# A change to a kernel

A Trainium2 kernel in raw Bass. Each change is traced through the code before it is run; then its result is given, and at the end why.

## The inputs

The reference program's inputs, by name, type and shape:

~~~text
x: float32 [128, 768]
src: int32 [2176]
dst: int32 [2176]
edge_attr_256: float32 [2176, 256]
L0_gnn_Wn: float32 [768, 768]
L0_gnn_bn: float32 [768]
L0_gnn_We: float32 [768, 256]
L0_gnn_be: float32 [768]
L0_gnn_W1: float32 [3, 768, 1536]
L0_gnn_b1: float32 [3, 768]
L0_gnn_ln_g: float32 [3, 768]
L0_gnn_ln_b: float32 [3, 768]
L0_gnn_W2: float32 [3, 768, 768]
L0_gnn_b2: float32 [3, 768]
L0_gnn_Wqkv: float32 [2304, 768]
L0_gnn_bqkv: float32 [2304]
L0_gnn_Wo: float32 [768, 768]
L0_gnn_bo: float32 [768]
L1_gnn_W: float32 [64, 64]
L1_gnn_attn_l: float32 [1, 12, 64]
L1_gnn_attn_r: float32 [1, 12, 64]
L1_gnn_W_res: float32 [64, 64]
L2_gnn_W1: float32 [768, 768]
L2_gnn_att_src1: float32 [768]
L2_gnn_att_dst1: float32 [768]
L2_gnn_b1: float32 [768]
L2_gnn_W2: float32 [768, 768]
L2_gnn_att_src2: float32 [768]
L2_gnn_att_dst2: float32 [768]
L2_gnn_b2: float32 [768]
L3_gnn_W1: float32 [768, 1024]
L3_gnn_a_src1: float32 [4, 256]
L3_gnn_a_dst1: float32 [4, 256]
L3_gnn_b1: float32 [1024]
L3_gnn_g1: float32 [1024]
L3_gnn_be1: float32 [1024]
L3_gnn_Wr1: float32 [768, 1024]
L3_gnn_br1: float32 [1024]
L3_gnn_W2: float32 [1024, 768]
L3_gnn_a_src2: float32 [1, 768]
L3_gnn_a_dst2: float32 [1, 768]
L3_gnn_b2: float32 [768]
L3_gnn_g2: float32 [768]
L3_gnn_be2: float32 [768]
L3_gnn_Wr2: float32 [1024, 768]
L3_gnn_br2: float32 [768]
~~~

## The kernel

This version passes the check below. Parts that the changes do not touch are left out, as marked.

~~~python
import concourse.bass as bass
from concourse import mybir
from contextlib import ExitStack
F32 = mybir.dt.float32
BF16 = mybir.dt.bfloat16
I32 = mybir.dt.int32
ALU = mybir.AluOpType
ACT = mybir.ActivationFunctionType
AX = mybir.AxisListType
P = 128
D = 768
DE = 256
E = 2176
EC = E // P
KC = D // P
HALF = D // 2
HC = 3
LAYERS = 3
H0, DH = 8, 96
H1, O1 = 12, 64
H3, O3 = 4, 256
D3 = H3 * O3
K3 = D3 // P
# ... lines 24 to 26 left out
UNIT = 1536
REGION = 9
RING = 2 * REGION
U_WN, U_WE, U_LAYER, U_Q, U_K, U_V, U_WO, U_C1, U_C2 = 0, 3, 9, 36, 39, 42, 45, 48, 51
U_G1, U_R1, U_G2, U_R2, U_END = 54, 58, 62, 66, 70
PRELUDE = 4
EDGE_CUTS = [0, EC // 2, EC]
def unit_index(u):
# ... lines 35 to 41 stand in the diff
ROW_COLS = [n // P for n in ROW_LEN]
ROW_AT = {}
for _g, _rows in enumerate(ROWS):
    _at = 0
    for _name, _n in _rows:
        ROW_AT[_name] = (_g, _at)
# ... lines 48 to 56 stand in the diff
    with ctx:
        def sb(name, shape, dt=F32):
            return ctx.enter_context(nc.sbuf_tensor(name, shape, dt))
        sems = {}
        def sem(name):
            if name not in sems:
                sems[name] = ctx.enter_context(nc.semaphore(name))
            return sems[name]
        ring = sb("ring", [P, RING * UNIT])
# ... lines 66 to 68 left out
        cols = sb("cols", [P, COLS])
        lncol = sb("lncol", [P, 2 * KC])
        ident = sb("ident", [P, P])
# ... lines 72 to 84 left out
        edge_sum = sb("edge_sum", [P, DE])
        edge_sumT = sb("edge_sumT", [P, 2, P])
        x = sb("x", [P, D])
        nodes = sb("nodes", [P, D])
        actT = sb("actT", [P, KC, P])
# ... lines 90 to 100 stand in the diff
        mhalf = sb("mhalf", [P, 1])
# ... lines 102 to 110 stand in the diff
        wlr = sb("wlr", [P, 2 * H1])
        RG = 2 * H1 * P + 4 * D + 4 * H0 * P - D
        region = sb("region", [P, RG])
        def part(at, n):
            return region[:, at:at + n]
        dst_hot = part(0, EC * P).rearrange("p (k n) -> p k n", k=EC)
        src_edge = part(EC * P, EC * (P + DE)).rearrange("p (k n) -> p k n", k=EC)
# ... lines 118 to 120 left out
        assert TAIL + 2 * sum(ROW_COLS) + 3 * P <= RG
        junk = [nodes[:, 0:HALF], nodes[:, HALF:D]]
        w_l = part(0, H1 * P).rearrange("p (h n) -> p h n", h=H1)
        w_r = part(H1 * P, H1 * P).rearrange("p (h n) -> p h n", h=H1)
        A0 = 2 * H1 * P
        q_nat, k_nat, v_nat = (part(A0 + i * D, D) for i in range(3))
        qT, kT, prob, probT = (part(A0 + 3 * D + i * H0 * P, H0 * P).rearrange("p (h n) -> p h n", h=H0)
# ... lines 128 to 140 stand in the diff
        block = ctx.enter_context(nc.Block())
        @block.sync
        def _(sp):
            def load(row, region_at, j):
                sp.dma_start(ring[:, bass.ds(region_at + j * UNIT, UNIT)],
                             stream_in[bass.ds(row, 1), :, :].rearrange("o p n -> (o p) n")
                             ).then_inc(sem(f"weights{j}_in"), 16)
            def load_edges(i):
                k = slice(EDGE_CUTS[i], EDGE_CUTS[i + 1])
                sp.dma_start(src_edge[:, k, P:P + DE], edge_in[:, k, :]).then_inc(sem(f"edges{i}_in"), 16)
            def load_vectors(name):
                at, n = ATT_AT[name]
                sp.dma_start(att[name], att_in[:, at:at + n].partition_broadcast(P)).then_inc(sem(name + "_att_in"), 16)
            sp.dma_start(x[:, :], x_in).then_inc(sem("x_in"), 16)
            sp.dma_start(edge_idx[:, EC:2 * EC], dst_in).then_inc(sem("dst_in"), 16)
            sp.dma_start(edge_idx[:, 0:EC], src_in).then_inc(sem("src_in"), 16)
            load(0, 0, 0)
            sp.dma_start(rows_f, rows_in).then_inc(sem("rows_in"), 16)
            load_edges(0)
            load(1, 0, 1)
            sp.wait_ge(sem("row_parts"), 1)
            at = col = 0
# ... lines 163 to 170 left out
            sp.wait_ge(sem("row_scratch"), 96)
# ... lines 172 to 174 left out
            load(3, 0, 3)
            sp.dma_start(cols[:, :], cols_in).then_inc(sem("cols_in"), 16)
            sp.dma_start(blka[:, :], blka_in).then_inc(sem("blka_in"), 16)
            sp.dma_start(blk[:, :], blk_in).then_inc(sem("blk_in"), 16)
            for j in range(REGION):
# ... lines 180 to 185 stand in the diff
                elif j == 3:
                    sp.wait_ge(sem("edge_proj"), 1)
                sp.wait_ge(sem(f"weights{j}_in"), 32 if j < PRELUDE else 16)
                load(PRELUDE + REGION + j, 0, j)
            with sp.Fori(0, LAYERS) as l:
                for j in range(REGION):
                    if j < 6:
                        sp.wait_ge(sem("hidden_proj"), 2 * l + 1 + j // 3)
                        sp.nop(nofuse=True)
                    else:
                        sp.wait_ge(sem("update_proj"), 2 * l + 1 + (1 if j > 6 else 0))
                        sp.nop(nofuse=True)
# ... lines 198 to 204 stand in the diff
                    sp.wait_ge(sem(["q_proj", "k_proj", "v_proj"][j // 3]), 1 if j % 3 == 0 else 2)
                elif j < 3:
                    sp.wait_ge(sem("out_proj"), 1 if j % 3 == 0 else 2)
                elif j < 6:
                    sp.wait_ge(sem("c1_proj"), 1 if j % 3 == 0 else 2)
                    sp.wait_ge(sem("c1_watt"), 1)
                else:
                    sp.wait_ge(sem("c2_proj"), 1)
# ... lines 213 to 228 stand in the diff
                             ).then_inc(sem("out_stored"), 16)
            sp.wait_ge(sem("out_stored"), 32)
        @block.gpsimd
        def _(pool):
            pool.iota(iota_i[:, 0:P], [[1, P]], base=0, channel_multiplier=-1).then_inc(sem("iotas"), 1)
            pool.iota(iota_i[:, P:2 * P], [[1, P]], base=0, channel_multiplier=0).then_inc(sem("iotas"), 1)
            pool.memset(onesf[:, :], 1.0).then_inc(sem("constants"), 1)
            pool.memset(ones3[:, :], 1.0).then_inc(sem("constants"), 1)
            pool.memset(mhalf[:, :], -0.5).then_inc(sem("mhalf"), 1)
            pool.memset(bd[:, :], 0.0).then_inc(sem("bd_zero"), 1)
            pool.wait_ge(sem("mhalf"), 1)
# ... lines 240 to 245 stand in the diff
        @block.tensor
        def _(pe):
            def arrived(u, j):
                pe.wait_ge(sem(f"weights{j}_in"), 16 * (u // REGION + (1 if j < PRELUDE else 0)))
            def add_row(dst, name, at, n, start=False, stop=True):
                g, off = ROW_AT[name]
                b = ROW_BASE[g]
                return pe.matmul(dst[:, 0:n], ones3[b:b + 3, :], row3[b:b + 3, bass.ds(at + off, n)],
                                 start=start, stop=stop)
            def products(u0, bank_, lhsT, chunks, half, w, ks, ready=None, stop=False):
                for k in ks:
                    b = (half * chunks + k) * w
                    u = u0 + b // UNIT
                    if b % UNIT == 0 or k == ks[0]:
                        arrived(u, u % REGION)
                    if ready is not None:
                        ready(k)
                    o = (u % RING) * UNIT + b % UNIT
                    mm = pe.matmul(bank_[:, 0:w], lhsT[:, k, :], ring[:, o:o + w],
                                   start=(k == 0), stop=(stop and k == chunks - 1))
                return mm
            def project(u0, banks, lhsT, chunks, done, row=None, at=0, more=None, w=HALF, ready=None):
                for half in range(2):
                    mm = products(u0, banks[half], lhsT, chunks, half, w, range(chunks),
                                  ready if half == 0 else None, stop=row is None)
                    if row is not None:
                        mm = add_row(banks[half], row, at + half * w, w)
                    mm.then_inc(sem(done), 1)
                    if more is not None:
                        more(half)
            def halves_of_actT(n):
                def ready(k):
                    if k % HC == 0:
                        pe.wait_ge(sem("actT"), n + k // HC)
# ... lines 280 to 293 left out
            pe.wait_ge(sem("ident"), 1)
# ... lines 295 to 324 left out
            pe.wait_ge(sem("edge_term"), 1)
            pe.wait_ge(sem("wlr"), 1)
            with pe.Fori(0, LAYERS) as l:
# ... lines 328 to 330 left out
                for half in range(2):
                    pe.wait_ge(sem("nodes"), 2 * l + half + 1)
                    for c in range(HC):
                        cc = half * HC + c
                        mm = pe.transpose(T[half][:, c * P:(c + 1) * P], nodes[:, cc * P:(cc + 1) * P], ident[:, :])
                    mm.then_inc(sem("actT_psum"), 1)
                    for c in range(HC):
                        cc = half * HC + c
# ... lines 339 to 344 left out
                            pe.wait_ge(sem("actT"), 2 * l + 3 + k // HC)
                        if k == KC or k == KC + HC:
                            pe.wait_ge(sem("aggT"), 2 * l + 1 + (k - KC) // HC)
# ... lines 348 to 373 left out
            for half in range(2):
                pe.wait_ge(sem("nodes"), 2 * LAYERS + half + 1)
                for c in range(HC):
                    cc = half * HC + c
                    mm = pe.transpose(T[half][:, c * P:(c + 1) * P], nodes[:, cc * P:(cc + 1) * P], ident[:, :])
                mm.then_inc(sem("actT_psum"), 1)
# ... lines 380 to 413 left out
            for half in range(2):
                pe.wait_ge(sem("attended"), half + 1)
                for c in range(HC):
                    cc = half * HC + c
                    mm = pe.transpose(G[half][:, c * P:(c + 1) * P], norm[:, cc * P:(cc + 1) * P], ident[:, :])
                mm.then_inc(sem("attnT_psum"), 1)
            project(U_WO, A[2:4], hidT, KC, "out_proj", "bo", 0,
                    ready=lambda k: pe.wait_ge(sem("attnT"), k // HC + 1) if k % HC == 0 else None)
            def x_transposes(n):
                for half in range(2):
                    pe.wait_ge(sem("x_ready"), 2 * n + half + 1)
                    for c in range(HC):
                        cc = half * HC + c
                        mm = pe.transpose(T[half][:, c * P:(c + 1) * P], x[:, cc * P:(cc + 1) * P], ident[:, :])
                    mm.then_inc(sem("actT_psum"), 1)
            x_transposes(0)
            pe.wait_ge(sem("actT"), 2 * LAYERS + 6)
            pe.wait_ge(sem("bd"), 4)
            pe.wait_ge(sem("masks"), 2)
            pe.wait_ge(sem("w_lr"), 4)
# ... lines 434 to 442 left out
                mm.then_inc(sem("b1_logits"), 1)
# ... lines 444 to 457 left out
                mm.then_inc(sem("b1_alphaT_psum"), 1)
# ... lines 459 to 464 left out
                    mm.then_inc(sem("b1_agg"), 1)
            def terms(bank_, lhsT, chunks, heads, name):
                pe.wait_ge(sem(name + "_watt"), 1)
                for k in range(chunks):
                    mm = pe.matmul(bank_[:, 0:2 * heads], lhsT[:, k, :], watt[name][:, k, :],
                                   start=(k == 0), stop=(k == chunks - 1))
                mm.then_inc(sem("conv_terms"), 1)
            def logits(eb, heads, name):
                pe.wait_ge(sem("conv_diag"), CONV[name] + 1)
                pe.matmul(eb[:, 0:heads * P], identb[:, :], mask2[:, 0:heads, :].rearrange("p h n -> p (h n)"),
                          start=True, stop=False)
                pe.matmul(eb[:, 0:heads * P], onesf[:, :], diag4[:, 0:heads, :].rearrange("p h n -> p (h n)"),
                          start=False, stop=True).then_inc(sem("conv_logits"), 1)
            def alpha_transposes(ab, heads, name):
                pe.wait_ge(sem("conv_alpha"), CONV[name] + 1)
                for h in range(heads):
                    mm = pe.transpose(ab[:, h * P:(h + 1) * P], e4[:, h, :], ident[:, :])
                mm.then_inc(sem("conv_alphaT_psum"), 1)
            def convolve(u0, banks, lhsT, heads, name, w, ready):
                for half in range(2):
                    mm = products(u0, banks[half], lhsT, KC, half, w, range(KC), ready if half == 0 else None,
                                  stop=True)
                    mm.then_inc(sem(name + "_proj"), 1)
                    if half == 0:
                        logits(G[0], heads, name)
                alpha_transposes(G[1], heads, name)
                pe.wait_ge(sem("conv_alphaT"), CONV[name] + 1)
            x_transposes(1)
            pe.wait_ge(sem("actT"), 2 * LAYERS + 8)
            terms(G[0], actT, KC, 1, "c1")
            convolve(U_C1, A[0:2], actT, 1, "c1", HALF, None)
            for c in range(KC):
                if c % HC == 0:
                    pe.wait_ge(sem("conv_h"), 2 * CONV["c1"] + c // HC + 1)
                pe.matmul(T[c // HC][:, (c % HC) * P:(c % HC + 1) * P], h_nat[:, c * P:(c + 1) * P],
                          alphaT4[:, 0, :], start=True, stop=True).then_inc(sem("c1_agg"), 1)
# ... lines 501 to 504 left out
            terms(G[0], hidT, KC, 1, "c2")
            convolve(U_C2, A[2:4], hidT, 1, "c2", HALF, None)
            for half in range(2):
                pe.wait_ge(sem("conv_h"), 2 * CONV["c2"] + half + 1)
                pe.matmul(A[half][:, 0:HALF], alphaT4[:, 0, :], h_nat[:, half * HALF:(half + 1) * HALF],
                          start=True, stop=False)
# ... lines 511 to 518 stand in the diff
                for h in (2 * half, 2 * half + 1):
# ... lines 520 to 561 stand in the diff
                for half in range(2):
                    act.wait_ge(sem("actT_psum"), n + half + 1)
                    act.copy(actT[:, half * HC:(half + 1) * HC, :].rearrange("p k n -> p (k n)"),
                             T[half][:, 0:HALF]).then_inc(sem("actT"), 1)
            copy_actT(0)
            act.wait_ge(sem("cnt"), 1)
            act.copy(edge_sum[:, :], G[0][:, P:P + DE]).then_inc(sem("edge_sum"), 1)
# ... lines 569 to 572 left out
            act.copy(degB[:, :], A[3][:, 0:P]).then_inc(sem("degB"), 1)
            with act.Fori(0, LAYERS) as l:
                for half in range(2):
                    act.wait_ge(sem("actT_psum"), 2 * l + 3 + half)
                    act.copy(actT[:, half * HC:(half + 1) * HC, :].rearrange("p k n -> p (k n)"),
                             T[half][:, 0:HALF]).then_inc(sem("actT"), 1)
                act.wait_ge(sem("ln_shift"), l + 1)
                act.activation(norm[:, HALF:D], A[1][:, 0:HALF], ACT.Identity, bias=mrs[:, 0:1],
                               scale=rstd[:, 0:1]).then_inc(sem("hidden_norm_b"), 1)
                act.wait_ge(sem("lncol"), 2 * l + 2)
                for c in range(HC):
                    act.wait_ge(sem("hidT_psum"), KC * l + HC)
                    act.activation(hidT[:, c, :], T[0][:, c * P:(c + 1) * P], ACT.Relu,
                                   bias=lncol[:, KC + c:KC + c + 1], scale=lncol[:, c:c + 1]
                                   ).then_inc(sem("hidT_a"), 1)
            copy_actT(2 * LAYERS + 2)
            for half in range(2):
                act.wait_ge(sem("k_proj"), half + 1)
                act.copy(k_nat[:, half * HALF:(half + 1) * HALF], A[2 + half][:, 0:HALF]).then_inc(sem("k_nat"), 1)
# ... lines 592 to 595 left out
            for half in range(2):
                act.wait_ge(sem("v_proj"), half + 1)
                act.copy(v_nat[:, half * HALF:(half + 1) * HALF], G[half][:, 0:HALF]).then_inc(sem("v_nat"), 1)
# ... lines 599 to 613 left out
                act.wait_ge(sem("b1_logits"), b + 1)
                act.activation(e12[:, 4 * b:4 * b + 4, :].rearrange("p h n -> p (h n)"), EB[b][:, :],
                               ACT.Copy).then_inc(sem("b1_raw"), 1)
            for b in range(3):
                act.wait_ge(sem("b1_max"), b + 1)
                for h in range(4 * b, 4 * b + 4):
                    ins = act.activation(e12[:, h, :], e12[:, h, :], ACT.Exp, bias=small[:, 16 + h:17 + h])
                ins.then_inc(sem("b1_exp"), 1)
                if b < 2:
                    act.wait_ge(sem("ft_psum"), b + 1)
                    act.copy(h_nat[:, b * HALF:(b + 1) * HALF], A[b][:, 0:HALF]).then_inc(sem("ft"), 1)
            AB = [A[0], A[1], T[1]]
            for b in range(3):
                act.wait_ge(sem("b1_alphaT_psum"), b + 1)
                act.copy(alphaT12[:, 4 * b:4 * b + 4, :].rearrange("p h n -> p (h n)"), AB[b][:, :]
                         ).then_inc(sem("b1_alphaT"), 1)
            def copy_h(banks, w, half, name):
                act.wait_ge(sem(name + "_proj"), half + 1)
                act.copy(h_nat[:, half * w:(half + 1) * w], banks[half][:, 0:w]).then_inc(sem("conv_h"), 1)
            def raw_logits(heads, name):
                act.wait_ge(sem("conv_logits"), CONV[name] + 1)
                for h in range(heads):
                    ins = act.activation(e4[:, h, :], G[0][:, h * P:(h + 1) * P], ACT.Identity,
                                         bias=small[:, heads + h:heads + h + 1])
                ins.then_inc(sem("conv_raw"), 1)
            def exponentials(heads, name):
                act.wait_ge(sem("conv_max"), CONV[name] + 1)
                for h in range(heads):
                    ins = act.activation(e4[:, h, :], e4[:, h, :], ACT.Exp, bias=small[:, 8 + h:9 + h])
                ins.then_inc(sem("conv_exp"), 1)
            def copy_alphaT(heads, name):
                act.wait_ge(sem("conv_alphaT_psum"), CONV[name] + 1)
                act.copy(alphaT4[:, 0:heads, :].rearrange("p h n -> p (h n)"), G[1][:, 0:heads * P]
                         ).then_inc(sem("conv_alphaT"), 1)
# ... lines 648 to 653 left out
            for c in range(HC):
                act.wait_ge(sem("c1_agg"), HC)
                act.activation(hidT[:, c, :], T[0][:, c * P:(c + 1) * P], ACT.Relu,
                               bias=cols[:, COL_C1B + c:COL_C1B + c + 1]).then_inc(sem("c1_outT_a"), 1)
            copy_h(A[2:4], HALF, 0, "c2")
            raw_logits(1, "c2")
            exponentials(1, "c2")
            copy_alphaT(1, "c2")
# ... lines 662 to 683 stand in the diff
            exponentials(1, "g2")
            copy_alphaT(1, "g2")
        @block.vector
        def _(v):
            done = [0]
            def step(ins):
                done[0] = done[0] + 1
                ins.then_inc(sem("vector_step"), 1)
                v.wait_ge(sem("vector_step"), done[0])
            v.wait_ge(sem("iotas"), 2)
            v.tensor_scalar(ident[:, :], iota_i[:, 0:P], 0.0, None, ALU.is_equal).then_inc(sem("ident"), 1)
# ... lines 695 to 709 left out
            v.wait_ge(sem("ident"), 1)
            v.tensor_copy(identb[:, :], ident[:, :]).then_inc(sem("identb"), 1)
            v.wait_ge(sem("blk_in"), 16)
            v.wait_ge(sem("bd_zero"), 1)
            for i in range(2):
                for q in range(2):
                    v.tensor_copy(bd[q * O1:(q + 1) * O1, i * P + q * O1:i * P + (q + 1) * O1],
                                  blk[q * O1:(q + 1) * O1, i * O1:(i + 1) * O1]).then_inc(sem("bd"), 1)
            for half in range(2):
                v.wait_ge(sem("node_proj"), half + 1)
                v.tensor_copy(nodes[:, half * HALF:(half + 1) * HALF], A[half][:, 0:HALF]).then_inc(sem("nodes"), 1)
            v.wait_ge(sem("edge_sums"), 1)
            v.tensor_copy(cnt[:, :], G[0][:, 0:P]).then_inc(sem("cnt"), 1)
# ... lines 723 to 732 left out
            for c in range(KC):
                ins = v.scalar_tensor_tensor(edge_term[:, c, :], degB[:, :], cols[:, COL_BE + c:COL_BE + c + 1],
                                             G[c // HC][:, (c % HC) * P:(c % HC + 1) * P], ALU.mult, ALU.add)
            ins.then_inc(sem("edge_term"), 1)
            v.wait_ge(sem("edge_term"), 1)
            v.wait_ge(sem("wlr_psum"), 1)
            v.tensor_copy(wlr[:, :], A[2][:, 0:2 * H1]).then_inc(sem("wlr"), 1)
# ... lines 740 to 745 left out
            def row_stats(n):
                step(v.bn_aggr(mv[:, :], stats[:, :]))
                v.tensor_scalar(veps[:, :], mv[:, 1:2], EPS, None, ALU.add).then_inc(sem("ln_var"), 1)
# ... lines 749 to 754 left out
            at = done[0]
            with v.Fori(0, LAYERS) as l:
                done[0] = l * LINKS + at
                v.tensor_copy(lncol[:, 0:KC], cols[:, bass.ds(l * KC + COL_LNG, KC)]).then_inc(sem("lncol"), 1)
                v.tensor_copy(lncol[:, KC:2 * KC], cols[:, bass.ds(l * KC + COL_LNB, KC)]).then_inc(sem("lncol"), 1)
                for half in range(2):
                    v.wait_ge(sem("agg_psum"), 2 * l + half + 1)
                    ins = v.tensor_tensor(aggT[:, half * HC:(half + 1) * HC, :].rearrange("p k n -> p (k n)"),
                                          G[half][:, 0:HALF],
                                          edge_term[:, half * HC:(half + 1) * HC, :].rearrange("p k n -> p (k n)"),
                                          ALU.add).then_inc(sem("aggT"), 1)
# ... lines 766 to 770 left out
                v.tensor_scalar(veps[:, :], mv[:, 1:2], EPS, None, ALU.add).then_inc(sem("ln_var"), 1)
# ... lines 772 to 774 left out
                normalise(norm[:, 0:P], A[0][:, 0:P]).then_inc(sem("hidden_norm_a"), 1)
                normalise(norm[:, P:HALF], A[0][:, P:HALF]).then_inc(sem("hidden_norm_a"), 1)
                v.wait_ge(sem("hidT_psum"), KC * l + KC)
                v.wait_ge(sem("lncol"), 2 * l + 2)
                for c in range(HC):
                    cc = HC + c
                    ins = v.tensor_scalar(hidT[:, cc, :], T[1][:, c * P:(c + 1) * P], lncol[:, cc:cc + 1],
                                          lncol[:, KC + cc:KC + cc + 1], ALU.mult, ALU.add)
                step(ins)
                hb = hidT[:, HC:2 * HC, :].rearrange("p k n -> p (k n)")
                v.tensor_scalar(hb, hb, 0.0, None, ALU.max).then_inc(sem("hidT_b"), 1)
                for half in range(2):
                    v.wait_ge(sem("update_proj"), 2 * l + half + 1)
# ... lines 788 to 845 stand in the diff
                              ).then_inc(sem("kT"), 1)
            for b in range(2):
                v.wait_ge(sem("scores"), b + 1)
                sc = A[2 + b][:, :].rearrange("p (h n) -> p h n", h=4)
                step(v.tensor_reduce(small[:, 16 + 4 * b:20 + 4 * b], sc, AX.X, ALU.max))
# ... lines 851 to 857 left out
            for b in range(2):
                v.wait_ge(sem("attn_psum"), b + 1)
                v.tensor_tensor(norm[:, b * HALF:(b + 1) * HALF].rearrange("p (h n) -> p h n", h=4),
                                A[b][:, 0:HALF].rearrange("p (h n) -> p h n", h=4),
                                small[:, 32 + 4 * b:36 + 4 * b].unsqueeze(2).broadcast_to([P, 4, DH]),
                                ALU.mult).then_inc(sem("attended"), 1)
            def block_end(banks, name, n, dst=x, ready="x_ready"):
                for half in range(2):
                    v.wait_ge(sem(name), half + 1)
                    s = slice(half * HALF, (half + 1) * HALF)
                    step(v.tensor_tensor(x[:, s], banks[half][:, 0:HALF], x[:, s], ALU.add))
                    step(v.bn_stats(stats[:, 6 * half:6 * half + 6], x[:, s]))
                row_stats(n)
# ... lines 871 to 877 stand in the diff
                v.wait_ge(sem("b1_raw"), b + 1)
                eb = e12[:, 4 * b:4 * b + 4, :]
                step(leaky(eb))
                v.tensor_reduce(small[:, 16 + 4 * b:20 + 4 * b], eb, AX.X, ALU.max, negate=True
                                ).then_inc(sem("b1_max"), 1)
            for b in range(3):
                v.wait_ge(sem("b1_exp"), b + 1)
                dn = small[:, 32 + 4 * b:36 + 4 * b]
                for h in range(4 * b, 4 * b + 4):
                    ins = v.tensor_tensor_reduce(e12[:, h, :], e12[:, h, :], cnt[:, :], 1.0, 0.0, ALU.mult, ALU.add,
                                                 small[:, 32 + h:33 + h])
                    done[0] += 1
                    ins.then_inc(sem("vector_step"), 1)
# ... lines 891 to 893 left out
                for h in range(4 * b, 4 * b + 4):
                    ins = v.tensor_scalar(e12[:, h, :], e12[:, h, :], small[:, 32 + h:33 + h], None, ALU.mult)
                ins.then_inc(sem("b1_alpha"), 1)
            for half in range(2):
                v.wait_ge(sem("b1_agg"), half + 1)
                s = slice(half * HALF, (half + 1) * HALF)
                step(v.scalar_tensor_tensor(x[:, s], A[2 + half][:, 0:HALF], 0.0, x[:, s], ALU.max, ALU.add))
                step(v.bn_stats(stats[:, 6 * half:6 * half + 6], x[:, s]))
            row_stats(LAYERS + 1)
            for half in range(2):
                s = slice(half * HALF, (half + 1) * HALF)
# ... lines 905 to 912 stand in the diff
                    ins = v.tensor_tensor(diag4[:, :, :], ident[:, :].unsqueeze(1).broadcast_to([P, heads, P]),
                                          small[:, 0:heads].unsqueeze(2).broadcast_to([P, heads, P]), ALU.mult)
                ins.then_inc(sem("conv_diag"), 1)
                v.wait_ge(sem("conv_raw"), CONV[name] + 1)
                e = e4[:, 0:heads, :]
                step(leaky(e))
                v.tensor_reduce(small[:, 8:8 + heads], e, AX.X, ALU.max, negate=True).then_inc(sem("conv_max"), 1)
                v.wait_ge(sem("conv_exp"), CONV[name] + 1)
                for h in range(heads):
                    ins = v.tensor_tensor_reduce(e4[:, h, :], e4[:, h, :], cnt_self[:, :], 1.0, 0.0, ALU.mult,
                                                 ALU.add, small[:, 12 + h:13 + h])
                    done[0] += 1
                    ins.then_inc(sem("vector_step"), 1)
                v.wait_ge(sem("vector_step"), done[0])
                if guard:
                    step(v.tensor_scalar(small[:, 12:12 + heads], small[:, 12:12 + heads], 1e-16, None, ALU.add))
                step(v.reciprocal(small[:, 16:16 + heads], small[:, 12:12 + heads]))
# ... lines 930 to 935 stand in the diff
                v.wait_ge(sem("c1_agg"), KC)
                v.tensor_scalar(hidT[:, cc, :], T[1][:, c * P:(c + 1) * P],
# ... lines 938 to 946 stand in the diff
                step(v.bn_stats(stats[:, 6 * half:6 * half + 6], T[half][:, :]))
# ... lines 948 to 959 stand in the diff
                step(v.bn_stats(stats[:, 6 * half:6 * half + 6], A[half][:, 0:HALF]))
            row_stats(LAYERS + 4)
            v.wait_ge(sem("gain2_in"), 16)
            for half in range(2):
                s = slice(half * HALF, (half + 1) * HALF)
                step(v.scalar_tensor_tensor(norm[:, s], A[half][:, 0:HALF], mv[:, 0:1], gain2[:, s],
# ... lines 966 to 968 left out
def _np_inputs(inputs):
# ... lines 970 to 979 left out
    mats += [halves(qkv[i * D:(i + 1) * D].T, HALF) for i in range(3)]
    mats += [halves(a["L0_gnn_Wo"].T, HALF), halves(a["L2_gnn_W1"], HALF), halves(a["L2_gnn_W2"], HALF)]
    mats += [halves(a["L3_gnn_W1"], 512), halves(a["L3_gnn_Wr1"], 512),
             halves(a["L3_gnn_W2"], HALF), halves(a["L3_gnn_Wr2"], HALF)]
    stream = np.concatenate(mats, axis=1)
    stream = stream.reshape(P, -1, UNIT).transpose(1, 0, 2)
# ... lines 986 to 994 stand in the diff
    W, Wr = a["L1_gnn_W"], a["L1_gnn_W_res"]
    wt = np.concatenate([W.T, Wr.T], axis=1)
    blk = np.concatenate([wt, wt], axis=0)
    blka = np.concatenate([W, W, a["L1_gnn_attn_l"][0].T, a["L1_gnn_attn_r"][0].T], axis=1)
    att = np.concatenate([a[n].reshape(-1) for n in (
# ... lines 1000 to 1017 left out
~~~

## The check

Each version is built for the chip and then run in the instruction-level simulator with its race detector on. The run must end, and the outputs must be finite and agree with the reference within bounds. A version can fail by a data race, a semaphore race, a deadlock, NaN or inf, wrong values, a read of memory that it has not written, or a refusal by the build. The simulator fills memory that was never written with NaN and refuses most reads of bytes that still belong to an earlier tile. The race detector takes semaphore waits and drains, with what follows from them, as order. Queue order serves between TensorE's matmuls and transposes, except in the row-tile case below; on another engine it does not order a compute instruction's write after an earlier compute instruction's read, whatever the distance. It also counts as data races, when nothing orders them, two engines on one PSUM bank and 32-partition quadrant, reads included; two matmuls from different row tiles of one tiling mode into one bank and quadrant; and two Pool instructions in which different Q7 cores both read or both write the same 16 partitions, the cores being counted from each operand's start partition. A wait on an engine's compute instruction covers its earlier compute instructions. Most reads of SBUF or PSUM bytes last written under another tensor's name are refused, padding included.

## Change 1, to the kernel above

~~~diff
--- before.py
+++ after.py
@@ -35,7 +35,7 @@
     return u if u < PRELUDE else u - (REGION - PRELUDE)
 ROWS = [
     [("bn", D)] + [("b1", LAYERS * D), ("b2", LAYERS * D)] + [("bo", D), ("c2b", D)],
-    [("bqkv", 3 * D), ("g1b", D3), ("r1b", D3), ("g2b", D), ("r2b", D), ("ln2b", D)],
+    [("bqkv", 3 * D), ("g1b", D3), ("g2b", D), ("r2b", D), ("ln2b", D)],
 ]
 ROW_BASE = [0, 32]
 ROW_LEN = [sum(n for _, n in g) for g in ROWS]
@@ -48,9 +48,11 @@
         _at += _n
 COL_BE, COL_C1B, COL_G1G, COL_G1B, COL_LNG = 0, KC, 2 * KC, 2 * KC + K3, 2 * KC + 2 * K3
 COL_LNB = COL_LNG + LAYERS * KC
-COLS = COL_LNB + LAYERS * KC
+COL_R1B = COL_LNB + LAYERS * KC
+COLS = COL_R1B + K3
 ATT_AT = {"c1": (0, 2 * D), "c2": (2 * D, 2 * D), "g1": (4 * D, 2 * D3), "g2": (4 * D + 2 * D3, 2 * D)}
 CONV = {"c1": 0, "c2": 1, "g1": 2, "g2": 3}
+TERMS = {"c1": 1, "c2": 2}
 GAIN2_AT = 6 * D + 2 * D3
 def gnn_kernel(nc, x_in, src_in, dst_in, edge_in, stream_in, cols_in, rows_in, blk_in, blka_in, att_in, out):
     ctx = ExitStack()
@@ -90,11 +92,9 @@
         hidT = sb("hidT", [P, K3, P])
         norm = sb("norm", [P, D3])
         h_nat = sb("h_nat", [P, D3])
-        pair = sb("pair", [P, 2, D3])
-        aggT = pair[:, 0, 0:D].rearrange("p (k n) -> p k n", k=KC)
-        edge_term = pair[:, 1, 0:D].rearrange("p (k n) -> p k n", k=KC)
-        resid = pair[:, 0, :]
-        residT = pair[:, 1, :].rearrange("p (k n) -> p k n", k=K3)
+        pair = sb("pair", [P, 2, D])
+        aggT = pair[:, 0, :].rearrange("p (k n) -> p k n", k=KC)
+        edge_term = pair[:, 1, :].rearrange("p (k n) -> p k n", k=KC)
         stats = sb("stats", [P, 12])
         mv = sb("mv", [P, 2])
         veps = sb("veps", [P, 1])
@@ -102,9 +102,6 @@
         mrs = sb("mrs", [P, 1])
         rstd = sb("rstd", [P, 1])
         small = sb("small", [P, 64])
-        e4 = sb("e4", [P, 4, P])
-        diag4 = sb("diag4", [P, 4, P])
-        alphaT4 = sb("alphaT4", [P, 4, P])
         bd = sb("bd", [P, 2 * P])
         blk = sb("blk", [P, 2 * O1])
         blka = sb("blka", [O1, 2 * O1 + 2 * H1])
@@ -128,13 +125,14 @@
                                for i in range(4))
         e12 = part(A0, H1 * P).rearrange("p (h n) -> p h n", h=H1)
         alphaT12 = part(A0 + H1 * P, H1 * P).rearrange("p (h n) -> p h n", h=H1)
-        att = {"c1": pair[:, :, :].rearrange("p a n -> p (a n)")[:, 0:2 * D], "c2": part(A0 + 2 * H1 * P, 2 * D),
-               "g1": part(0, 2 * D3), "g2": part(A0, 2 * D)}
-        gain2 = part(A0 + 2 * H1 * P + 2 * D, D)
-        assert A0 + 2 * H1 * P + 3 * D <= RG and 2 * D3 <= A0
-        watt = {n: sb("watt_" + n, [P, k, 2 * h]) for n, k, h in
-                (("c1", KC, 1), ("c2", KC, 1), ("g1", KC, H3), ("g2", K3, 1))}
-        wpart = sb("wpart", [P, 2, 2, K3])
+        e4, diag4, alphaT4 = (part(i * 4 * P, 4 * P).rearrange("p (h n) -> p h n", h=4) for i in range(3))
+        V0 = 12 * P
+        att = {"c1": sb("att_c1", [P, 2 * D])[:, :], "c2": pair[:, :, :].rearrange("p a n -> p (a n)")[:, 0:2 * D],
+               "g1": part(V0, 2 * D3), "g2": part(V0 + 2 * D3, 2 * D)}
+        gain2 = part(V0 + 2 * D3 + 2 * D, D)
+        assert V0 + 2 * D3 + 3 * D <= RG
+        watt = {n: sb("watt_" + n, [P, KC, 2]) for n in ("c1", "c2")}
+        wpart = sb("wpart", [P, 2, 2, KC])
         bank = [ctx.enter_context(nc.psum_tensor(f"bank{i}", [P, 512], F32)) for i in range(8)]
         A, T, G = bank[0:4], bank[4:6], bank[6:8]
         scratch = nc.dram_tensor("row_parts", [3, sum(ROW_LEN)], BF16).ap()
@@ -180,6 +178,7 @@
                 if j < PRELUDE:
                     sp.wait_ge(sem(f"weights{j}_in"), 16)
                 load(PRELUDE + j, REGION * UNIT, j)
+            load_vectors("c1")
             for j in range(REGION):
                 if j < 3:
                     sp.wait_ge(sem("node_products"), 1 if j == 0 else 2)
@@ -198,7 +197,7 @@
                     sp.wait_ge(sem(f"weights{j}_in"), 16 * l + (48 if j < PRELUDE else 32))
                     sp.nop(nofuse=True)
                     load(l * REGION + (PRELUDE + 2 * REGION + j), ((l + 1) % 2) * (REGION * UNIT), j)
-            load_vectors("c1")
+            load_vectors("c2")
             for u in range(U_G1, U_END):
                 j = u % REGION
                 if u < U_G1 + REGION:
@@ -213,16 +212,12 @@
                     sp.wait_ge(sem("c2_watt"), 1)
                 sp.wait_ge(sem(f"weights{j}_in"), 16 * (u // REGION - (0 if j < PRELUDE else 1)))
                 load(unit_index(u), (u // REGION % 2) * REGION * UNIT, j)
-                if u == U_G1 + REGION - 1:
-                    sp.wait_ge(sem("attended"), 2)
-                    load_vectors("c2")
+                if u == U_G1 + REGION + 2:
+                    sp.wait_ge(sem("b1_agg"), 2)
+                    load_vectors("g1")
+                    load_vectors("g2")
                     sp.dma_start(gain2, att_in[:, GAIN2_AT:GAIN2_AT + D].partition_broadcast(P)
                                  ).then_inc(sem("gain2_in"), 16)
-                if u == U_G1 + REGION + 2:
-                    sp.wait_ge(sem("b1_logits"), 3)
-                    load_vectors("g1")
-                    sp.wait_ge(sem("b1_alphaT_psum"), 3)
-                    load_vectors("g2")
             for i in range(2):
                 sp.wait_ge(sem("out_ready"), i + 1)
                 sp.dma_start(out[:, i * HALF:(i + 1) * HALF], norm[:, i * HALF:(i + 1) * HALF]
@@ -240,6 +235,15 @@
             pool.wait_ge(sem("edge_sums"), 1)
             pool.memset(w_l, 0.0).then_inc(sem("w_zero"), 1)
             pool.memset(w_r, 0.0).then_inc(sem("w_zero"), 1)
+            pool.wait_ge(sem("w_zero"), 2)
+            pool.wait_ge(sem("wlr"), 1)
+            for i, w in enumerate((w_l, w_r)):
+                for q in range(2):
+                    s = slice(q * O1, (q + 1) * O1)
+                    pool.tensor_copy(w[s, q:H1:2, :],
+                                     wlr[s, i * H1 + q:(i + 1) * H1:2].unsqueeze(2).broadcast_to([O1, H1 // 2, P])
+                                     ).then_inc(sem("w_lr"), 1)
+                    pool.wait_ge(sem("w_lr"), 2 * i + q + 1)
             with pool.Fori(0, LAYERS + 6) as n:
                 pool.wait_ge(sem("ln_var"), n + 1)
                 pool.tensor_tensor(rstd[:, :], veps[:, :], mhalf[:, :], ALU.pow).then_inc(sem("ln_rstd"), 1)
@@ -511,8 +515,24 @@
                 add_row(A[half], "c2b", half * HALF, HALF).then_inc(sem("c2_agg"), 1)
             x_transposes(2)
             pe.wait_ge(sem("actT"), 2 * LAYERS + 10)
-            terms(G[0], actT, KC, H3, "g1")
-            convolve(U_G1, A[0:2], actT, H3, "g1", 512, None)
+            project(U_G1, A[0:2], actT, KC, "g1_proj", w=512)
+            def residual(cs):
+                for c in cs:
+                    for k in range(KC):
+                        b = (c // 4 * KC + k) * 512
+                        if c % 4 == 0 and b % UNIT == 0:
+                            arrived(U_R1 + b // UNIT, (U_R1 + b // UNIT) % REGION)
+                        o = (U_R1 % RING) * UNIT + b + c % 4 * P
+                        mm = pe.matmul(A[2 + c // 4][:, (c % 4) * P:(c % 4 + 1) * P], ring[:, o:o + P],
+                                       actT[:, k, :], start=(k == 0), stop=(k == KC - 1))
+                    if c % 4 == 3:
+                        mm.then_inc(sem("r1_proj"), 1)
+            residual(range(2))
+            logits(G[0], H3, "g1")
+            residual(range(2, 7))
+            alpha_transposes(G[1], H3, "g1")
+            residual([7])
+            pe.wait_ge(sem("conv_alphaT"), CONV["g1"] + 1)
             for half in range(2):
                 add_row(T[half], "g1b", half * 512, 512, start=True)
                 pe.wait_ge(sem("conv_h"), 2 * CONV["g1"] + half + 1)
@@ -520,42 +540,29 @@
                     mm = pe.matmul(T[half][:, (h % 2) * O3:(h % 2 + 1) * O3], alphaT4[:, h, :],
                                    h_nat[:, h * O3:(h + 1) * O3], start=False, stop=True, skip_group_check=True)
                 mm.then_inc(sem("g1_agg"), 1)
-            products(U_R1, A[2], actT, KC, 0, 512, range(KC))
-            add_row(A[2], "r1b", 0, 512).then_inc(sem("r1_proj"), 1)
             for c in range(K3):
                 if c % 4 == 0:
                     pe.wait_ge(sem("g1_norm"), c // 4 + 1)
                 pe.transpose(G[c // 4][:, (c % 4) * P:(c % 4 + 1) * P], norm[:, c * P:(c + 1) * P],
                              ident[:, :]).then_inc(sem("g1_normT_psum"), 1)
-            products(U_R1, A[3], actT, KC, 1, 512, range(KC))
-            add_row(A[3], "r1b", 512, 512).then_inc(sem("r1_proj"), 1)
-            def resid_transposes(half):
-                pe.wait_ge(sem("resid"), half + 1)
-                for c in range(4):
-                    cc = half * 4 + c
-                    mm = pe.transpose(A[half][:, c * P:(c + 1) * P], resid[:, cc * P:(cc + 1) * P], ident[:, :])
-                mm.then_inc(sem("residT_psum"), 1)
-            resid_transposes(0)
-            pe.wait_ge(sem("g1_outT"), 1)
-            products(U_G2, T[0], hidT, K3, 0, HALF, range(4))
-            resid_transposes(1)
-            pe.wait_ge(sem("g1_outT"), 2)
-            products(U_G2, T[0], hidT, K3, 0, HALF, range(4, K3), stop=True).then_inc(sem("g2_proj"), 1)
-            terms(G[0], hidT, K3, 1, "g2")
-            products(U_G2, T[1], hidT, K3, 1, HALF, range(K3), stop=True).then_inc(sem("g2_proj"), 1)
+            project(U_G2, T, hidT, K3, "g2_proj", ready=lambda k: pe.wait_ge(sem("g1_outT"), k + 1))
+            products(U_R2, A[2], hidT, K3, 0, HALF, range(4))
             logits(G[0], 1, "g2")
-            for half in range(2):
-                products(U_R2, A[2 + half], hidT, K3, half, HALF, range(K3))
-                add_row(A[2 + half], "r2b", half * HALF, HALF, stop=False)
-                add_row(A[2 + half], "ln2b", half * HALF, HALF).then_inc(sem("r2_proj"), 1)
-                if half == 0:
-                    alpha_transposes(G[1], 1, "g2")
-                    pe.wait_ge(sem("conv_alphaT"), CONV["g2"] + 1)
-                    for i in range(2):
-                        pe.wait_ge(sem("conv_h"), 2 * CONV["g2"] + i + 1)
-                        pe.matmul(A[i][:, 0:HALF], alphaT4[:, 0, :], h_nat[:, i * HALF:(i + 1) * HALF],
-                                  start=True, stop=False)
-                        add_row(A[i], "g2b", i * HALF, HALF).then_inc(sem("g2_agg"), 1)
+            products(U_R2, A[2], hidT, K3, 0, HALF, range(4, K3))
+            add_row(A[2], "r2b", 0, HALF, stop=False)
+            add_row(A[2], "ln2b", 0, HALF).then_inc(sem("r2_proj"), 1)
+            products(U_R2, A[3], hidT, K3, 1, HALF, range(2))
+            alpha_transposes(G[1], 1, "g2")
+            products(U_R2, A[3], hidT, K3, 1, HALF, range(2, 3))
+            pe.wait_ge(sem("conv_alphaT"), CONV["g2"] + 1)
+            for i in range(2):
+                pe.wait_ge(sem("conv_h"), 2 * CONV["g2"] + i + 1)
+                pe.matmul(A[i][:, 0:HALF], alphaT4[:, 0, :], h_nat[:, i * HALF:(i + 1) * HALF],
+                          start=True, stop=False)
+                add_row(A[i], "g2b", i * HALF, HALF).then_inc(sem("g2_agg"), 1)
+            products(U_R2, A[3], hidT, K3, 1, HALF, range(3, K3))
+            add_row(A[3], "r2b", HALF, HALF, stop=False)
+            add_row(A[3], "ln2b", HALF, HALF).then_inc(sem("r2_proj"), 1)
         @block.scalar
         def _(act):
             def copy_actT(n):
@@ -662,22 +669,15 @@
             copy_h(A[2:4], HALF, 1, "c2")
             copy_actT(2 * LAYERS + 8)
             copy_h(A[0:2], 512, 0, "g1")
+            copy_h(A[0:2], 512, 1, "g1")
             raw_logits(H3, "g1")
             exponentials(H3, "g1")
             copy_alphaT(H3, "g1")
-            copy_h(A[0:2], 512, 1, "g1")
-            act.wait_ge(sem("r1_proj"), 1)
-            act.copy(resid[:, 0:512], A[2][:, :]).then_inc(sem("resid"), 1)
             for c in range(K3):
-                if c % 4 == 0:
-                    act.wait_ge(sem("g1_normT_psum"), c + 4)
-                ins = act.activation(hidT[:, c, :], G[c // 4][:, (c % 4) * P:(c % 4 + 1) * P], ACT.Relu,
-                                     bias=cols[:, COL_G1B + c:COL_G1B + c + 1],
-                                     scale=cols[:, COL_G1G + c:COL_G1G + c + 1])
-                if c % 4 == 3:
-                    ins.then_inc(sem("g1_relu"), 1)
-            act.wait_ge(sem("r1_proj"), 2)
-            act.copy(resid[:, 512:1024], A[3][:, :]).then_inc(sem("resid"), 1)
+                act.wait_ge(sem("g1_normT_psum"), c + 1)
+                act.activation(hidT[:, c, :], G[c // 4][:, (c % 4) * P:(c % 4 + 1) * P], ACT.Relu,
+                               bias=cols[:, COL_G1B + c:COL_G1B + c + 1],
+                               scale=cols[:, COL_G1G + c:COL_G1G + c + 1]).then_inc(sem("g1_relu"), 1)
             copy_h(T, HALF, 0, "g2")
             copy_h(T, HALF, 1, "g2")
             raw_logits(1, "g2")
@@ -788,58 +788,39 @@
                     nh = nodes[:, half * HALF:(half + 1) * HALF]
                     v.tensor_tensor(nh, A[2 + half][:, 0:HALF], nh, ALU.add).then_inc(sem("nodes"), 1)
             done[0] = at + LAYERS * LINKS
-            v.wait_ge(sem("w_zero"), 2)
-            v.wait_ge(sem("wlr"), 1)
-            for i, w in enumerate((w_l, w_r)):
-                for q in range(2):
-                    s = slice(q * O1, (q + 1) * O1)
-                    v.tensor_copy(w[s, q:H1:2, :],
-                                  wlr[s, i * H1 + q:(i + 1) * H1:2].unsqueeze(2).broadcast_to([O1, H1 // 2, P])
-                                  ).then_inc(sem("w_lr"), 1)
             weighed = [0]
             def junk_of_two():
                 if weighed[0] >= 2:
                     v.wait_ge(sem("weighed"), weighed[0] - 1)
                 return junk[weighed[0] % 2]
-            def weigh(name, u0, chunks, w, heads):
+            def weigh(name, u0):
                 v.wait_ge(sem(name + "_att_in"), 16)
-                o = w * 2 // heads
-                a = att[name]
-                for b in range(2 * chunks):
-                    half, k = b // chunks, b % chunks
-                    u = u0 + b * w // UNIT
-                    if b * w % UNIT == 0:
-                        v.wait_ge(sem(f"weights{u % REGION}_in"), 16 * (u // REGION + (1 if u % REGION < PRELUDE else 0)))
-                    at = (u % RING) * UNIT + b * w % UNIT
+                for b in range(2 * KC):
+                    half, k = b // KC, b % KC
+                    if b * HALF % UNIT == 0:
+                        u = u0 + b * HALF // UNIT
+                        v.wait_ge(sem(f"weights{u % REGION}_in"),
+                                  16 * (u // REGION + (1 if u % REGION < PRELUDE else 0)))
+                    at = (u % RING) * UNIT + b * HALF % UNIT
                     for i in range(2):
-                        if heads == 1:
-                            v.tensor_tensor_reduce(junk_of_two(), ring[:, at:at + w],
-                                                   a[:, i * D + half * w:i * D + half * w + w], 1.0, 0.0,
-                                                   ALU.mult, ALU.add, wpart[:, i, half, k:k + 1]
-                                                   ).then_inc(sem("weighed"), 1)
-                            weighed[0] += 1
-                        else:
-                            for h in range(heads // 2):
-                                hh = half * (heads // 2) + h
-                                v.tensor_tensor_reduce(junk_of_two()[:, 0:o], ring[:, at + h * o:at + (h + 1) * o],
-                                                       a[:, i * D3 + hh * o:i * D3 + (hh + 1) * o], 1.0, 0.0,
-                                                       ALU.mult, ALU.add,
-                                                       watt[name][:, k, i * heads + hh:i * heads + hh + 1]
-                                                       ).then_inc(sem("weighed"), 1)
-                                weighed[0] += 1
+                        v.tensor_tensor_reduce(junk_of_two(), ring[:, at:at + HALF],
+                                               att[name][:, i * D + half * HALF:i * D + (half + 1) * HALF], 1.0, 0.0,
+                                               ALU.mult, ALU.add, wpart[:, i, half, k:k + 1]
+                                               ).then_inc(sem("weighed"), 1)
+                        weighed[0] += 1
                 v.wait_ge(sem("weighed"), weighed[0])
-                if heads > 1:
-                    v.nop(nofuse=True).then_inc(sem(name + "_watt"), 1)
-                else:
-                    v.tensor_tensor(watt[name][:, :, :].rearrange("p k i -> p i k"), wpart[:, :, 0, 0:chunks],
-                                    wpart[:, :, 1, 0:chunks], ALU.add).then_inc(sem(name + "_watt"), 1)
+                v.tensor_tensor(watt[name][:, :, :].rearrange("p k i -> p i k"), wpart[:, :, 0, :],
+                                wpart[:, :, 1, :], ALU.add).then_inc(sem(name + "_watt"), 1)
+                v.wait_ge(sem(name + "_watt"), 1)
+            v.wait_ge(sem("nodes"), 2 * LAYERS + 2)
+            step(v.tensor_tensor(x[:, :], x[:, :], nodes[:, :], ALU.add))
+            v.wait_ge(sem("actT_psum"), 2 * LAYERS + 4)
+            weigh("c1", U_C1)
             for half in range(2):
                 v.wait_ge(sem("q_proj"), half + 1)
                 v.tensor_scalar(q_nat[:, half * HALF:(half + 1) * HALF], A[half][:, 0:HALF], DH ** -0.5, None,
                                 ALU.mult).then_inc(sem("q_nat"), 1)
-            v.wait_ge(sem("nodes"), 2 * LAYERS + 2)
-            step(v.tensor_tensor(x[:, :], x[:, :], nodes[:, :], ALU.add))
-            weigh("c1", U_C1, KC, HALF, 1)
+            weigh("c2", U_C2)
             for b in range(2):
                 v.wait_ge(sem("kT_psum"), b + 1)
                 v.tensor_copy(kT[0:DH, 4 * b:4 * b + 4, :].rearrange("p h n -> p (h n)"), A[b][0:DH, :]
@@ -871,7 +852,6 @@
                 for half in range(2):
                     s = slice(half * HALF, (half + 1) * HALF)
                     normalise(dst[:, s], x[:, s]).then_inc(sem(ready), 1)
-            weigh("c2", U_C2, KC, HALF, 1)
             block_end(A[2:4], "out_proj", LAYERS)
             v.wait_ge(sem("x_ready"), 2)
             for b in range(3):
@@ -905,8 +885,9 @@
                 normalise(x[:, s], x[:, s]).then_inc(sem("x_ready"), 1)
             v.wait_ge(sem("x_ready"), 4)
             def attention(heads, name, guard):
-                v.wait_ge(sem("conv_terms"), CONV[name] + 1)
-                step(v.tensor_copy(small[:, 0:2 * heads], G[0][:, 0:2 * heads]))
+                if name in watt:
+                    v.wait_ge(sem("conv_terms"), TERMS[name])
+                    step(v.tensor_copy(small[:, 0:2 * heads], G[0][:, 0:2 * heads]))
                 if heads == 1:
                     ins = v.tensor_scalar(diag4[:, 0, :], ident[:, :], small[:, 0:1], None, ALU.mult)
                 else:
@@ -930,6 +911,24 @@
                 for h in range(heads):
                     ins = v.tensor_scalar(e4[:, h, :], e4[:, h, :], small[:, 16 + h:17 + h], None, ALU.mult)
                 ins.then_inc(sem("conv_alpha"), 1)
+            def terms_of(banks, heads, name, w):
+                v.wait_ge(sem(name + "_att_in"), 16)
+                o = 2 * w // heads if heads > 1 else w
+                for half in range(2):
+                    v.wait_ge(sem(name + "_proj"), half + 1)
+                    for i in range(2):
+                        for h in range(w // o):
+                            at = half * (w // o) + h
+                            v.tensor_tensor_reduce(junk_of_two()[:, 0:o], banks[half][:, h * o:(h + 1) * o],
+                                                   att[name][:, 2 * w * i + at * o:2 * w * i + (at + 1) * o],
+                                                   1.0, 0.0, ALU.mult, ALU.add,
+                                                   small[:, i * heads + at:i * heads + at + 1] if heads > 1 else
+                                                   small[:, 20 + 2 * half + i:21 + 2 * half + i]
+                                                   ).then_inc(sem("weighed"), 1)
+                            weighed[0] += 1
+                v.wait_ge(sem("weighed"), weighed[0])
+                if heads == 1:
+                    step(v.tensor_tensor(small[:, 0:2], small[:, 20:22], small[:, 22:24], ALU.add))
             attention(1, "c1", False)
             for c in range(HC):
                 cc = HC + c
@@ -938,9 +937,9 @@
                                 cols[:, COL_C1B + cc:COL_C1B + cc + 1], 0.0, ALU.add, ALU.max
                                 ).then_inc(sem("c1_outT_b"), 1)
             attention(1, "c2", False)
-            weigh("g1", U_G1, KC, 512, H3)
             block_end(A[0:2], "c2_agg", LAYERS + 2)
             v.wait_ge(sem("x_ready"), 6)
+            terms_of(A[0:2], H3, "g1", 512)
             attention(H3, "g1", True)
             for half in range(2):
                 v.wait_ge(sem("g1_agg"), half + 1)
@@ -948,12 +947,14 @@
             row_stats(LAYERS + 3)
             for half in range(2):
                 normalise(norm[:, half * 512:(half + 1) * 512], T[half][:, :]).then_inc(sem("g1_norm"), 1)
-            weigh("g2", U_G2, K3, HALF, 1)
-            for half in range(2):
-                v.wait_ge(sem("residT_psum"), half + 1)
-                v.wait_ge(sem("g1_relu"), half + 1)
-                hh = hidT[:, half * 4:half * 4 + 4, :].rearrange("p k n -> p (k n)")
-                v.tensor_tensor(hh, A[half][:, :], hh, ALU.add).then_inc(sem("g1_outT"), 1)
+            for c in range(K3):
+                if c % 4 == 0:
+                    v.wait_ge(sem("r1_proj"), c // 4 + 1)
+                v.wait_ge(sem("g1_relu"), c + 1)
+                v.scalar_tensor_tensor(hidT[:, c, :], A[2 + c // 4][:, (c % 4) * P:(c % 4 + 1) * P],
+                                       cols[:, COL_R1B + c:COL_R1B + c + 1], hidT[:, c, :], ALU.add, ALU.add
+                                       ).then_inc(sem("g1_outT"), 1)
+            terms_of(T, 1, "g2", HALF)
             attention(1, "g2", True)
             for half in range(2):
                 v.wait_ge(sem("g2_agg"), half + 1)
@@ -986,9 +987,9 @@
     def columns(v):
         return v.reshape(-1, P).T
     cols = np.concatenate([columns(a[n]) for n in ("L0_gnn_be", "L2_gnn_b1", "L3_gnn_g1", "L3_gnn_be1",
-                                                   "L0_gnn_ln_g", "L0_gnn_ln_b")], axis=1)
+                                                   "L0_gnn_ln_g", "L0_gnn_ln_b", "L3_gnn_br1")], axis=1)
     row = {"bn": "L0_gnn_bn", "b1": "L0_gnn_b1", "b2": "L0_gnn_b2", "bo": "L0_gnn_bo", "c2b": "L2_gnn_b2",
-           "bqkv": "L0_gnn_bqkv", "g1b": "L3_gnn_b1", "r1b": "L3_gnn_br1", "g2b": "L3_gnn_b2",
+           "bqkv": "L0_gnn_bqkv", "g1b": "L3_gnn_b1", "g2b": "L3_gnn_b2",
            "r2b": "L3_gnn_br2", "ln2b": "L3_gnn_be2"}
     rows = np.concatenate([np.concatenate([a[row[n]].reshape(-1) for n, _ in g]).reshape(P, -1) for g in ROWS],
                           axis=1)
~~~

### Trace

1. Hunks in order.
- ROWS drops `("r1b", D3)`. COLS gains `COL_R1B` with K3 columns. `TERMS` is new.
- `pair` shrinks to [P, 2, D]; `resid` and `residT` go.
- `e4`, `diag4` and `alphaT4` leave their own tensors for `region` columns 0 to 1535.
- `att` moves: c1 to its own tensor, c2 to `pair`, g1 and g2 and `gain2` to `region` from V0 = 1536. `watt` keeps c1 and c2 only; `wpart` shrinks.
- SP: c1 vectors load early, c2 after the layers, g1, g2 and gain2 after `b1_agg` 2.
- Pool takes over the four `w_lr` copies.
- PE: g1 uses `project` into A[0:2]; `residual` writes A[2:4] transposed; g2 and r2 are re-sequenced.
- ACT: copies of g1 and g2 are re-ordered; the Relu loop waits per chunk.
- Vector: `weigh` serves c1 and c2 only; `terms_of` reads PSUM banks A[0:2] and T; `g1_outT` becomes eight steps.
- Host: `br1` moves from rows to cols.

2. Rows and columns. Group 1 becomes 2304 + 1024 + 3*768 = 5632 = 44*128, so `n // P` is whole. The `br1` columns are concatenated last, and COL_R1B = COL_LNB + LAYERS*KC is the last offset. `add_row` for "r1b" is gone with its name. This agrees.

3. Space. Removed per partition: three [4, 128] fp32 tensors (6144 B), 2048 B of `pair`, and the larger `watt`s. Added: `att_c1` 6144 B and 32 B of `cols`. The total falls. RG = 3072 + 3072 + 4096 - 768 = 9472; V0 + 2048 + 2304 = 5888, so the assert holds.

4. Does the region aliasing race? Columns 0 to 1535 were `w_l`, read by PE for the b1 logits. The first `diag4` write is in `attention(1, "c1", ...)`, after Vector has waited for `b1_agg` 2, which PE increments after those logits. `e4` is written by ACT only after `conv_logits`, itself behind `conv_diag`. g1 at 1536..3583, g2 at 3584..5119 and gain2 at 5120..5887 overlay `w_r`, `e12` and `alphaT12`. `sp.wait_ge(sem("b1_agg"), 2)` follows every reader, since the aggregation reads `alphaT12` last. It closes.

5. Do the Pool copies clash with the memsets on another core's partitions? A copy starting at partition 64 counts its cores from 64, unlike the full memset. `pool.wait_ge(sem("w_zero"), 2)` stands before the first copy, and each copy waits for its own `w_lr` value 1, 2, 3, 4. `wlr` is produced by Vector before its layer loop and needs no later Pool work. The slices have 6 columns on both sides. PE's `w_lr` 4 is met.

6. `weigh("c1")` uses `nodes` as junk. `actT_psum` 10 covers the last two transposes of `nodes` (1-2 first, 3-8 in layers, 9-10 after), and `step` covers the add. Units 48..53 arrive from the last layer trip: row 40 + j is u = 45 + j, and those loads wait only on hidden and update products. c2 vectors overwrite `pair` after `update_proj` 6, past every read of `aggT` and `edge_term`. `wpart` is reused only after `v.wait_ge(sem(name + "_watt"), 1)`. No cycle and no race here.

7. SP's wait on `b1_agg` after u = 65: units 66 to 69 (U_R2) are loaded later, and b1 needs none of them. No deadlock appears.

8. `residual`: U_R1 % 18 = 4, base 6144. First c = 0, k = 0: o = 6144, unit 58 awaited; k = 3 gives b = 1536, unit 59. c = 4 awaits 60 and 61. Last c = 7, k = 5: b = 5632, plus 384, plus 128 ends at 6144, exactly four units. Each column group finishes before the next `start`, so clearing bits does no harm to its data. The result is [feature, node], fitting `hidT`. A[2:4] were read by ACT for c2, and PE has waited on `conv_h` 4. Correct.

9. Who reads A[0] after `g1_proj` reaches 1? ACT: `copy_h(A[0:2], 512, 0, "g1")`, that is `act.wait_ge(sem(name + "_proj"), half + 1)` and then `act.copy(h_nat[...], banks[half][:, 0:w])`. Vector: `terms_of(A[0:2], H3, "g1", 512)`, with `v.wait_ge(sem(name + "_proj"), half + 1)` and then `tensor_tensor_reduce(..., banks[half][:, h * o:(h + 1) * o], ...)`. Both cover all 128 partitions of bank A[0].
Is there an order between them? Vector's remaining waits are `g1_att_in`, from SP after `b1_agg`, and `weighed`, its own. ACT waits on `actT_psum` before this and on `g1_proj`. Neither engine waits on `conv_h` or `weighed` of the other before its read. The next meeting point is `conv_diag`, then `conv_logits`, after both reads. The Trainium skill's PSUM page states that ScalarE and VectorE on one bank and quadrant collide, reads against reads included. This is a PSUM bank conflict that no wait prevents. The same holds for A[1] at `g1_proj` 2.

10. g2 repeats it: `copy_h(T, HALF, 0, "g2")` and `terms_of(T, 1, "g2", HALF)` both start on `g2_proj` 1 and read T[0]. Nothing separates them.

11. The Relu loop: PE puts four transposes into G[0], each incrementing `g1_normT_psum`. ACT now waits `c + 1`, so at c = 0 it reads G[0] at value 1 while PE may be writing chunk 1 into the same bank. The removed wait was `c + 4` once per bank. This is a second kind of conflict, a TensorE write against a ScalarE read, on disjoint columns of one bank. The column difference does not help, because the page's rule goes by bank and quadrant.

12. Remaining places. The `g1_outT` loop reads A[2] after `r1_proj` 1 and A[3] after `r1_proj` 2, both after the bank's last product, and ACT is not on those banks. PE's `ready` waits `g1_outT` k + 1, eight in all, matching. `terms_of` takes one PSUM input and one SBUF input per instruction, which is legal. Its `att` offsets are 1024*i + 256*at for g1 and 768*i + 384*half for g2, within the loaded vectors. `conv_terms` reaches 1 and 2, matching TERMS.

13. Weighing: shapes, counts, space and values hold in the printed lines, and no cycle is found. The first fault met is the unordered ACT and Vector read of A[0] after `g1_proj` 1, absent any order on every schedule; the G[0] conflict and the T conflict follow it. The forecast is a data race of the PSUM bank kind.

Verdict before the run: it fails with a data race (chance of passing: 4 in 100).

### Result

The version failed with a data race.

~~~text
PsumBankConflict: PSUM bank conflict (core 0): DVE READ(bank0) and the earlier Activation READ(bank0) both use PSUM bank 0, partitions 0-31, and nothing orders them: the earlier instruction is Activation instruction #77 and engine DVE is only synchronized with Activation instructions through #76.
Prior Instruction I-1449 : ACT TensorCopy wait:S[g1_proj]>=1 out=[dt.float32@h_nat_set:[[1024, 128], [1, 512]]] in=[dt.float32@bank0_set:[[512, 128], [1, 512]]]  update:S[conv_h]++1
Current Instruction I-1907 : DVE TENSOR_TENSOR_REDUCE wait:S[weighed]>=47 out=[dt.float32@nodes_set:[[768, 128], [1, 256]], dt.float32@small_set:[[64, 128], [1, 1]]] in=[dt.float32@bank0_set:[[512, 128], [1, 256]], dt.float32@region_set+1536:[[9472, 128], [1, 256]], 0, 1] isa_opcode=174 verify=True op_name=TENSOR_TENSOR_REDUCE rd1_en=True subdim=0 shape=CustomDveShape.TTSS imm2=0.0 row=1 perf_max=0 stateful=False 
~~~

## Trying a fix

Steps 9 and 10 found it: instruction #77 is ACT's `copy_h` of `bank0`, A[0], behind `g1_proj` 1. The DVE reduce carries `weighed` 47 and is ordered only through ACT #76. `terms_of` needs `conv_h`, for T too; step 11's G[0] and G[1] reads need whole-bank waits.

~~~diff
--- before.py
+++ after.py
@@ -675,5 +675,5 @@
             copy_alphaT(H3, "g1")
             for c in range(K3):
-                act.wait_ge(sem("g1_normT_psum"), c + 1)
+                act.wait_ge(sem("g1_normT_psum"), c // 4 * 4 + 4)
                 act.activation(hidT[:, c, :], G[c // 4][:, (c % 4) * P:(c % 4 + 1) * P], ACT.Relu,
                                bias=cols[:, COL_G1B + c:COL_G1B + c + 1],
@@ -917,4 +917,5 @@
                 for half in range(2):
                     v.wait_ge(sem(name + "_proj"), half + 1)
+                    v.wait_ge(sem("conv_h"), 2 * CONV[name] + half + 1)
                     for i in range(2):
                         for h in range(w // o):
~~~

`conv_h` reaches 5 and 6 with the g1 copies and 7 and 8 with the g2 copies, so each Vector read follows ACT's read of that bank. ACT makes those copies before `raw_logits`, so no cycle forms through `conv_diag`. The Relu loop waits for 4, then 8, which PE reaches without ACT. No space changes. The remaining risk is a fault hidden later, in the re-sequenced g2 part or behind left-out lines. Chance of passing: 85 in 100.

The patched version passed the check.

The pass confirms that waits on `conv_h` and on four transposes at a time leave no conflict that the check sees; the patched version was not run on a chip. The patch cures the fault and keeps Vector's terms read from PSUM. It gives up the overlap of both engines' reads of one bank and the per-chunk start of the Relu loop. Neither hunk was run alone: no run shows that the first, the Relu loop's, is needed, though the code does, as step 11 says. One sentence of the try is too strong: PE does not reach 4 and 8 "without ACT". Its g1 aggregation waits on `conv_h` and `conv_alphaT` from ACT, and the transposes come after that. ACT's increments of both stand before its Relu loop, so no cycle forms.

## Why change 1 failed

The deciding rule, in the PSUM page and the check, is that two engines on one bank and quadrant need an order, reads included. In the first kernel only ACT read the g1 projection in A[0:2]; Vector took its terms from the matmul result in G[0]. For G[0] and G[1], one ACT wait per bank, `c + 4`, kept the Relu reads behind all four transposes.

On a chip the fault is real when the two reads overlap: the page measures ScalarE-read with VectorE-read raising `PSUM_COLLISION`, and says that colliding readers mostly get wrong data.

The trace in hindsight. Step 9 decided it, with the shared wait and the read-against-read rule; the result confirms that pair.

Step 6 is false in "those loads wait only on hidden and update products": each also waits on `weights{j}_in`. Its conclusion stands. Step 1 is false in "copies of g1 and g2 are re-ordered": on ACT only the second g1 copy moves, ahead of `raw_logits`, and the two g2 copies keep their place; nothing later rests on this.

Step 4 rested partly on left-out PE lines for the last readers of `w_l`, `w_r` and `alphaT12`.

Step 10 (T for g2) and step 11 (G[0] between PE and ACT) follow from the code, but no run reported either. The patched version has neither: Vector also waits on `conv_h` 7 and 8 before it reads T[0] and T[1], and ACT waits on `g1_normT_psum` 4 and 8 before it reads G[0] and G[1].

To carry over. When a change makes a second engine read a PSUM bank and quadrant that another engine already reads, look for an order between the two readers. When a wait for a whole bank becomes a wait per chunk, check that no matrix instruction into the same bank and quadrant is left unordered with the read.
